# A change to a kernel

A Trainium2 kernel in raw Bass for eight cores. Each change is traced through the code before it is run; then its result is given, and at the end why.

## The inputs

From the reference program:

~~~python
kernel_name = 'mk_recurrent_d1_jaxref_r8_241f96'
_drawn_inputs = setup_inputs
def setup_inputs(seed: int=0):
    np.random.seed(seed)
    _w = jnp.asarray
    def _L0_attn_setup():
        import jax, jax.numpy as jnp
        import numpy as np
        H = 512
        D = H // 4
        key = jax.random.key(seed)
        k1, k2, k3, k4, k5 = jax.random.split(key, 5)
        x = jax.random.normal(k1, (4, 512, H), dtype=jnp.float32)
        s_in = 1.0 / np.sqrt(H)
        Wqkv = jax.random.normal(k2, (H, 3 * D), dtype=jnp.float32) * s_in
        bqkv = jax.random.normal(k3, (3 * D,), dtype=jnp.float32) * 0.01
        Wo = jax.random.normal(k4, (D, H), dtype=jnp.float32) * (1.0 / np.sqrt(D))
        bo = jax.random.normal(k5, (H,), dtype=jnp.float32) * 0.01
        return {'x': x, 'Wqkv': Wqkv, 'bqkv': bqkv, 'Wo': Wo, 'bo': bo}
    _L0_attn_in = _L0_attn_setup()
    def _L0_ffn_setup():
        import jax, jax.numpy as jnp
        import numpy as np
        H = 512
        I = 1792
        G = 128
        def dequant(q, s, g=G):
            O, In = q.shape
            return (q.reshape(O, In // g, g).astype(s.dtype) * s[:, :, None]).reshape(O, In)
        key = jax.random.key(seed)
        ks = jax.random.split(key, 7)
        x = jax.random.normal(ks[0], (2, 256, H), dtype=jnp.float32)
        def mk_qlinear(kq, ksc, out_d, in_d):
            q = jax.random.randint(kq, (out_d, in_d), -8, 8, dtype=jnp.int32)
            s = jax.random.uniform(ksc, (out_d, in_d // G), dtype=jnp.float32, minval=0.005, maxval=0.02)
            return (q, s)
        gate_q, gate_s = mk_qlinear(ks[1], ks[2], I, H)
        up_q, up_s = mk_qlinear(ks[3], ks[4], I, H)
        down_q, down_s = mk_qlinear(ks[5], ks[6], H, I)
        return {'x': x, 'gate_q': gate_q, 'gate_s': gate_s, 'up_q': up_q, 'up_s': up_s, 'down_q': down_q, 'down_s': down_s}
    _L0_ffn_in = _L0_ffn_setup()
    _d = {'L0_attn_x': _L0_attn_in['x'], 'L0_attn_Wqkv': _L0_attn_in['Wqkv'], 'L0_attn_bqkv': _L0_attn_in['bqkv'], 'L0_attn_Wo': _L0_attn_in['Wo'], 'L0_attn_bo': _L0_attn_in['bo'], 'L0_ffn_gate_q': _L0_ffn_in['gate_q'], 'L0_ffn_gate_s': _L0_ffn_in['gate_s'], 'L0_ffn_up_q': _L0_ffn_in['up_q'], 'L0_ffn_up_s': _L0_ffn_in['up_s'], 'L0_ffn_down_q': _L0_ffn_in['down_q'], 'L0_ffn_down_s': _L0_ffn_in['down_s']}
    _x0 = _d['L0_attn_x']
    _d['L0_attn_x'] = jax.random.normal(jax.random.fold_in(jax.random.key(seed), 1), (1, 2048, 512), dtype=_x0.dtype)
    del _x0
    return _d
def setup_inputs(seed=0):
    import zlib
    import numpy as np
    out = dict(_drawn_inputs(seed))
    spreads = {}
    factors = {'L0_attn_bo': 2.688}
    for name, (base, spread) in spreads.items():
        noise = np.random.default_rng([zlib.crc32(name.encode()), seed]).standard_normal(out[name].shape)
        drawn = base * np.exp(spread * noise) if base else spread * noise
        out[name] = jnp.asarray(drawn.astype(out[name].dtype))
    for name, factor in factors.items():
        out[name] = (out[name] * factor).astype(out[name].dtype)
    return out
~~~

## The kernel

This version passes the check below. Parts that the changes do not touch are left out, as marked.

~~~python
from contextlib import ExitStack
import concourse.bass as bass
from concourse import mybir
F32 = mybir.dt.float32
F16 = mybir.dt.float16
BF16 = mybir.dt.bfloat16
I32 = mybir.dt.int32
ALU = mybir.AluOpType
ACT = mybir.ActivationFunctionType
AX_X = mybir.AxisListType.X
AX_XY = mybir.AxisListType.XY
CORES = 8
P = 128
ROWS = 2048
OWN = ROWS // CORES
HID = 512
D = HID // 4
INNER = 1792
LN_EPS = 1e-5
HT = HID // P
OT = INNER // P
RT = ROWS // P
QT = OWN // P
BANK = 512
GROUPS = ((0, 2), (2, 4), (4, 8), (8, 12), (12, 16))
NG = len(GROUPS)
# ... lines 27 to 29 left out
PAIRS = OT // 2
GATE_AT = 0
UP_AT = GATE_AT + OT * HT
DOWN_AT = UP_AT + OT * HT
BO_AT = DOWN_AT + HT * OT
# ... lines 35 to 44 left out
INVERSE_BITS = float((127 + 127) << 23)
SPLITS = ((0, 0), (0, 1), (1, 0))
POOL_LAST, DVE_LAST = (0, 1), (2, 3)
P_RING = 4
S_RING = 5
PV_LAG = 4
H_RING = 3
Y_RING = 4
# ... lines 53 to 58 stand in the diff
    def down(tile):
        return [("y", tile, j) for j in range(HT)]
    steps = []
    for u in range(PAIRS):
        gu = gate_up(u)
        if u == 0:
            steps.append(gu)
        elif u == 1:
            steps.append(gu + down(0) + down(1))
# ... lines 68 to 95 stand in the diff
    return kind != "y" and tile in POOL_ADDS and at == HT - 1
def both_added(tile):
# ... lines 98 to 104 stand in the diff
        gate16 = sb("gate16", [P, HT, INNER], F16)
        up16 = sb("up16", [P, HT, INNER], F16)
        down16 = sb("down16", [P, OT, HID], F16)
        cols = sb("cols", [P, COLUMNS], F32)
        gate_col = cols[:, GATE_AT:UP_AT].rearrange("p (o g) -> p o g", g=HT)
        up_col = cols[:, UP_AT:DOWN_AT].rearrange("p (o g) -> p o g", g=HT)
        down_col = cols[:, DOWN_AT:BO_AT].rearrange("p (j t) -> p j t", t=OT)
        bo_col = cols[:, BO_AT:BQKV_AT]
        bqkv_col = cols[:, BQKV_AT:COLUMNS]
        gate_dq = sb("gate_dq", [P, OT, HT], F32)
        up_dq = sb("up_dq", [P, OT, HT], F32)
        down_dq = sb("down_dq", [P, HT, OT], F32)
# ... lines 117 to 121 left out
        ident = sb("ident", [P, P], F32)
# ... lines 123 to 132 left out
        unfit = sb("unfit", [P, 4], F32)
# ... lines 134 to 138 left out
        xnT = sb("xnT", [P, 2, HT, ROWS], F16)
        bn6 = sb("bn6", [P, RT, 6], F32)
        mean_var = sb("mean_var", [P, RT, 2], F32)
        var_eps = sb("var_eps", [P, RT], F32)
        minus_mean = sb("minus_mean", [P, RT], F32)
        minus_half = sb("minus_half", [P, RT], F32)
        x_add = sb("x_add", [P, RT], F32)
# ... lines 146 to 152 stand in the diff
        q16 = sb("q16", [P, 2, OWN], F16)
        k16 = sb("k16", [P, 2, ROWS], F16)
        v16 = sb("v16", [P, 2, RT, D + 1], F16)
        max_parts = sb("max_parts", [P, QT, NG], F32)
        max_col = sb("max_col", [P, QT], F32)
        max_less = sb("max_less", [P, QT], F32)
        neg_max = sb("neg_max", [P, OWN], F16)
# ... lines 160 to 165 left out
        g32 = sb("g32", [P, G_RING, 2, OWN], F32)
        u32 = sb("u32", [P, G_RING, 2, OWN], F32)
        silu32 = sb("silu32", [P, 2, OWN], F32)
        h32 = sb("h32", [P, 2, 2, OWN], F32)
        h16 = sb("h16", [P, H_RING, 2, 2, OWN], F16)
        y_part = sb("y_part", [P, Y_RING, HT, OWN], F32)
        bank = [ctx.enter_context(nc.psum_tensor(f"bank{b}", [P, BANK], F32)) for b in range(8)]
        k_ps, v_ps, max_ps, q_ps = bank[2], bank[3], bank[4:6], bank[6]
# ... lines 174 to 179 stand in the diff
            rstd_ready xn_ready xn_act_ready xn_transposed xn_hi_ready xn_lo_ready q_product
            k_product v_product q32_ready k32_ready q_hi_ready q_lo_ready
# ... lines 182 to 189 stand in the diff
        def drained(item):
            if drained_by_vector(item):
                return s["dve_drained"], DVE_ITEMS.index(item) + 1
            return s["act_drained"], ACT_ITEMS.index(item) + 1
        def produced(item):
            return s["ffn_product"], FFN_ITEMS.index(item) // 2 + 1
        def ffn_out(item):
            pair, half = divmod(FFN_ITEMS.index(item), 2)
            held = ffn_ps[(pair - AHEAD) % F_RING]
            if pair < AHEAD:
                held = bank[7] if pair % 2 == 0 else bank[6] if pair < EARLY else bank[5]
            return held[:, half * OWN:(half + 1) * OWN]
        def silu_of(u):
# ... lines 203 to 208 stand in the diff
            return bank[xT_at(t)].rearrange("p (i r) -> p i r", r=P)
        def early(pair):
            return FFN_ITEMS[2 * pair:2 * pair + 2]
        def tiles_of(c):
            return range(*GROUPS[c])
        def rows_of(c):
            return slice(GROUPS[c][0] * P, GROUPS[c][1] * P)
# ... lines 216 to 219 left out
        outv = outT.rearrange("(j p) r -> p j r", p=P)
        block = ctx.enter_context(nc.Block())
        @block.sync
        def _(sp):
            xv = x.rearrange("(t p) h -> p t h", p=P)
            for c in range(NG):
                t0, t1 = GROUPS[c]
# ... lines 227 to 232 stand in the diff
            sp.wait_ge(s["out_stored"], 16 * (1 + len(DVE_LAST)))
        @block.gpsimd
        def _(pool):
            nc.gpsimd.memset(ones16[:], 1.0).then_inc(s["ones_ready"], 1)
            nc.gpsimd.memset(ones_rows[:], 1.0).then_inc(s["ones_ready"], 1)
            nc.gpsimd.memset(ident[:], 0.0).then_inc(s["ident_zeroed"], 1)
            nc.gpsimd.memset(shift_up[:], float(2 ** SHIFT_EXP)).then_inc(s["consts_ready"], 1)
# ... lines 240 to 246 left out
            nc.gpsimd.memset(ysum[:], 0.0).then_inc(s["ysum_zeroed"], 1)
# ... lines 248 to 252 left out
            def scale_w(m):
                part = slice(m * D, (m + 1) * D)
                pool.wait_ge(s["fit_ready"], 1)
                nc.gpsimd.tensor_scalar(wqkv32[:, :, part], wqkv32[:, :, part], fit[:, 0:1], 0.0,
                                        ALU.mult, ALU.add).then_inc(s["w_scaled"], 1)
            def w_lo(m, n):
# ... lines 259 to 261 left out
                nc.gpsimd.tensor_tensor(wqkv16[:, 1, :, part], wqkv32[:, :, part],
                                        wqkv16[:, 0, :, part], ALU.subtract).then_inc(s["wqv_ready"], 1)
# ... lines 264 to 290 left out
            def add_y(tile):
                js = [j for j in range(HT) if not drained_by_vector(("y", tile, j))]
                pool.wait_ge(*drained(("y", tile, js[-1])))
                if tile == 0:
                    pool.wait_ge(s["ysum_zeroed"], 1)
                else:
                    pool.wait_ge(s["y_added"], tile)
                nc.gpsimd.tensor_tensor(ysum[:, js[0]:], ysum[:, js[0]:],
                                        y_part[:, tile % Y_RING, js[0]:], ALU.add
                                        ).then_inc(s["y_added"], 1)
            def h_lo(u):
                pool.wait_ge(s["h_hi_ready"], u + 1)
                nc.gpsimd.tensor_tensor(h16[:, u % H_RING, 1], h32[:, u % 2], h16[:, u % H_RING, 0],
                                        ALU.subtract).then_inc(s["h_lo_ready"], 1)
            def add_gate_up(tile):
                for n, (kind, dst) in enumerate((("g", g32), ("u", u32))):
                    pool.wait_ge(*drained((kind, tile, HT - 1)))
                    pool.wait_ge(*drained((kind, tile, HT - 2)))
                    nc.gpsimd.tensor_tensor(dst[:, tile // 2 % G_RING, tile % 2, :],
                                            dst[:, tile // 2 % G_RING, tile % 2, :],
                                            y_part[:, tile % Y_RING, n, :], ALU.add
                                            ).then_inc(s["gu_added"], 1)
# ... lines 313 to 340 left out
            for u in range(MAIN, len(FFN_STEPS)):
                if u == MAIN:
                    add_gate_up(FIRST_Y)
                if u < PAIRS:
                    h_lo(u - 1)
# ... lines 346 to 352 stand in the diff
            pool.wait_ge(s["final_silu"], j1)
            pool.wait_ge(s["attn_stored"], j1)
            nc.gpsimd.tensor_tensor(ysum[:, j0:j1], ysum[:, j0:j1], attnT[:, j0:j1], ALU.mult
                                    ).then_inc(s["final_pool_scaled"], 1)
            pool.wait_ge(s["final_pool_scaled"], 1)
            nc.gpsimd.tensor_tensor(x_res[:, j0:j1], ysum[:, j0:j1], x_res[:, j0:j1], ALU.add
                                    ).then_inc(s["final_pool_ready"], 1)
        @block.scalar
        def _(act):
            act.dma_start(wqkv32[:], wqkv.rearrange("(i p) f -> p i f", p=P)
                          ).then_inc(s["weights_landed"], 16)
            act.dma_start(cols[:], columns).then_inc(s["scales_landed"], 16)
# ... lines 365 to 369 left out
            def w_hi(m):
                part = slice(m * D, (m + 1) * D)
                if m == 1:
                    nc.scalar.activation(wqkv16[:, 0, :, part], wqkv32[:, :, part], ACT.Copy,
                                         scale=fit[:, 0:1]).then_inc(s["w_hi_ready"], 1)
# ... lines 375 to 378 left out
            def store_q():
                act.wait_ge(s["q_product"], 1)
                args = dict(scale=qkv_unscale[:, 0:1], bias=bqkv_sc[:, 0:1])
# ... lines 382 to 385 left out
            def store_k_hi(c):
                act.wait_ge(s["k_product"], c + 1)
                nc.scalar.activation(k16[:, 0, rows_of(c)], k_ps[:, 0:width(c)], ACT.Identity,
                                     scale=qkv_unscale[:, 0:1], bias=bqkv_sc[:, 1:2]
                                     ).then_inc(s["k_hi_ready"], 1)
            def store_k32(c):
                if c >= 2:
                    act.wait_ge(s["k_lo_ready"], c - 1)
                nc.scalar.activation(k32[:, c % 2, 0:width(c)], k_ps[:, 0:width(c)], ACT.Identity,
                                     scale=qkv_unscale[:, 0:1], bias=bqkv_sc[:, 1:2]
                                     ).then_inc(s["k32_ready"], 1)
            def store_v(c):
                act.wait_ge(s["v_product"], c + 1)
                nc.scalar.activation(v16[:, 0, GROUPS[c][0]:GROUPS[c][1], 0:D],
                                     v_ps[:, 0:width(c)].rearrange("p (t d) -> p t d", d=D), ACT.Copy,
                                     scale=qkv_unscale[:, 0:1]).then_inc(s["v_hi_ready"], 1)
            def normalise(t):
                act.wait_ge(s["rstd_ready"], group_of(t) + 1)
                nc.scalar.activation(x_rows[:, t, :], x_rows[:, t, :], ACT.Identity,
                                     scale=x_mul[:, t:t + 1], bias=x_add[:, t:t + 1]
                                     ).then_inc(s["xn_act_ready"], 1)
            def drain(item):
                kind, tile, at = item
                act.wait_ge(*produced(item))
                if kind == "y":
                    if tile >= Y_RING:
                        act.wait_ge(s["y_added"], tile - Y_RING + 1)
                    if tile in POOL_ADDS:
                        act.wait_ge(s["gu_added"], both_added(tile))
                    dst, scale = y_part[:, tile % Y_RING, at, :], down_dq[:, at, tile:tile + 1]
                elif added_by_pool(item):
                    if tile >= Y_RING:
                        act.wait_ge(s["y_added"], tile - Y_RING + 1)
                    dst, scale = ((y_part[:, tile % Y_RING, 0, :], gate_dq) if kind == "g" else
                                  (y_part[:, tile % Y_RING, 1, :], up_dq))
                    scale = scale[:, tile, at:at + 1]
                else:
                    if tile // 2 >= G_RING:
                        act.wait_ge(s["h_ready"], tile // 2 - G_RING + 1)
                    dst = (g32 if kind == "g" else u32)[:, tile // 2 % G_RING, tile % 2, :]
                    scale = (gate_dq if kind == "g" else up_dq)[:, tile, at:at + 1]
# ... lines 427 to 440 left out
            def h_hi(u):
                act.wait_ge(s["h_ready"], u + 1)
                if u >= H_RING:
                    act.wait_ge(*produced(("y", 2 * (u - H_RING) + 1, HT - 1)))
                nc.scalar.activation(h16[:, u % H_RING, 0], h32[:, u % 2], ACT.Copy
                                     ).then_inc(s["h_hi_ready"], 1)
# ... lines 447 to 510 left out
            def store_attention(j):
                act.wait_ge(s["attn_product"], j + 1)
                src = (tail_ps, o_ps)[j // 2][:, (j % 2) * OWN:(j % 2 + 1) * OWN]
                nc.scalar.activation(attnT[:, j, :], src, ACT.Identity, scale=attn_unscale[:, 0:1],
                                     bias=bo_col[:, j:j + 1]).then_inc(s["attn_stored"], 1)
            u_last = PAIRS - 1
            def last_silu(b):
                act.wait_ge(*drained(("g", 2 * u_last + b, HT - 1)))
                act.wait_ge(s["h_ready"], u_last)
                nc.scalar.activation(silu_of(u_last)[:, b], g32[:, u_last % G_RING, b], ACT.Silu
                                     ).then_inc(s["silu_done"], 1)
            def last_h_hi(b):
                act.wait_ge(s["h_ready"], u_last + b + 1)
                act.wait_ge(*produced(("y", 2 * (u_last - H_RING) + 1, HT - 1)))
                nc.scalar.activation(h16[:, u_last % H_RING, 0, b], h32[:, u_last % 2, b], ACT.Copy
                                     ).then_inc(s["h_hi_ready"], 1)
            for u in range(MAIN, len(FFN_STEPS)):
                for n, item in enumerate(i for i in FFN_STEPS[u] if not drained_by_vector(i)):
                    if n == 2 and u < PAIRS:
# ... lines 530 to 552 stand in the diff
        @block.vector
        def _(dve):
            small = [0]
            def chain(op):
                small[0] += 1
                op.then_inc(s["dve_small"], 1)
                dve.wait_ge(s["dve_small"], small[0])
# ... lines 560 to 566 left out
            def moments(c):
                dve.wait_ge(s["stats_ready"], c + 1)
                for t in tiles_of(c):
                    last = nc.vector.bn_aggr(mean_var[:, t, :], bn6[:, t, :])
                last.then_inc(s["moments_ready"], 1)
# ... lines 572 to 589 left out
            def split_v(c):
                dve.wait_ge(s["v_hi_ready"], c + 1)
                t0, t1 = GROUPS[c]
                nc.vector.scalar_tensor_tensor(v16[:, 1, t0:t1, 0:D],
                                               v_ps[:, 0:width(c)].rearrange("p (t d) -> p t d", d=D),
                                               qkv_unscale[:, 0:1], v16[:, 0, t0:t1, 0:D],
                                               ALU.mult, ALU.subtract).then_inc(s["v_lo_ready"], 1)
# ... lines 597 to 602 left out
            def reduce_scores(c):
                for qt in range(QT):
                    item = c * QT + qt
                    dve.wait_ge(s["max_product"], item + 1)
                    nc.vector.reduce_max(max_parts[:, qt, c:c + 1], max_ps[item % 2][:, 0:width(c)], AX_X
                                         ).then_inc(s["max_reduced"], 1)
# ... lines 609 to 635 stand in the diff
                    dve.wait_ge(s["gu_added"], both_added(2 * u))
                if 2 * u + 1 in POOL_ADDS:
                    dve.wait_ge(s["gu_added"], both_added(2 * u + 1))
                else:
                    dve.wait_ge(*drained(("u", 2 * u + 1, HT - 1)))
                if u >= 2:
                    dve.wait_ge(s["h_lo_ready"], u - 1)
                nc.vector.tensor_tensor(h32[:, u % 2], silu_of(u), u32[:, u % G_RING], ALU.mult
                                        ).then_inc(s["h_ready"], 1)
# ... lines 645 to 663 left out
            nc.vector.reduce_max(row_max[:], turned_ps[0:4, :], AX_X).then_inc(s["row_max_ready"], 1)
# ... lines 665 to 676 left out
            powers_of_two(slice(0, 3)).then_inc(s["fit_ready"], 1)
# ... lines 678 to 720 left out
            dve.wait_ge(s["max_reduced"], NG * QT)
            nc.vector.reduce_max(max_col[:], max_parts[:], AX_X).then_inc(s["max_done"], 1)
            dve.wait_ge(s["max_done"], 1)
            nc.vector.tensor_scalar(max_less[:], max_col[:], shift_less[:, 0:1], -(2.0 ** -SHIFT_EXP),
                                    ALU.subtract, ALU.mult).then_inc(s["max_moved"], 1)
            dve.wait_ge(s["max_moved"], 1)
            for qt in range(QT):
                last = nc.vector.tensor_scalar(neg_max[:, qt * P:(qt + 1) * P], ident[:],
                                               max_less[:, qt:qt + 1], None, ALU.mult)
            last.then_inc(s["shift_ready"], 1)
            def fit_wo():
                dve.wait_ge(s["wo_absmax_spread"], 1)
                chain(nc.vector.tensor_copy(bound[:, 3:4], spread_ps[:, 0:1]))
                powers_of_two(slice(3, 4)).then_inc(s["wo_fit_ready"], 1)
                dve.wait_ge(s["wo_fit_ready"], 1)
                chain(nc.vector.tensor_scalar(unfit[:, 3:4].bitcast(I32), fit[:, 3:4].bitcast(I32), -1.0,
                                              INVERSE_BITS, ALU.mult, ALU.add))
                nc.vector.tensor_tensor(attn_unscale[:], unfit[:, 3:4], unfit[:, 1:2], ALU.mult)
            def wo_lo():
# ... lines 740 to 745 stand in the diff
            split_v(4)
            for kp in range(KP):
                if kp < 3:
# ... lines 749 to 751 left out
                nc.vector.tensor_tensor(p16[:, kp % P_RING, 1], scores_of(kp),
                                        p16[:, kp % P_RING, 0], ALU.subtract
                                        ).then_inc(s["p_lo_ready"], 1)
# ... lines 755 to 764 stand in the diff
                nc.vector.reciprocal(inv_sum[:], sums[:, :, D]).then_inc(s["sum_inverted"], 1)
                dve.wait_ge(s["sum_inverted"], 1)
                for qt in range(QT):
                    last = nc.vector.tensor_scalar(o_norm[:, qt, :], sums[:, qt, 0:D],
                                                   inv_sum[:, qt:qt + 1], None, ALU.mult)
                last.then_inc(s["o_scaled"], 1)
            def split_o():
                dve.wait_ge(s["o_hi_ready"], 1)
# ... lines 773 to 783 stand in the diff
                dve.wait_ge(*drained(("u", 2 * u_last + b, HT - 1)))
                dve.wait_ge(s["h_lo_ready"], u_last - 1)
                nc.vector.tensor_tensor(h32[:, u_last % 2, b], silu_of(u_last)[:, b], u32[:, u_last % G_RING, b],
                                        ALU.mult).then_inc(s["h_ready"], 1)
            def last_h_lo(b):
                dve.wait_ge(s["h_hi_ready"], u_last + b + 1)
                nc.vector.tensor_tensor(h16[:, u_last % H_RING, 1, b], h32[:, u_last % 2, b],
                                        h16[:, u_last % H_RING, 0, b], ALU.subtract
                                        ).then_inc(s["last_h_lo_ready"], 1)
            for u in range(MAIN, len(FFN_STEPS)):
                for n, item in enumerate(i for i in FFN_STEPS[u] if drained_by_vector(i)):
                    if u == MAIN and n == 5:
                        normalise_o()
                    if n == (4 if u == MAIN else 3) and u < PAIRS:
# ... lines 798 to 821 stand in the diff
            def transpose_xn(t):
                if t in ACT_NORMALISES:
                    pe.wait_ge(s["xn_act_ready"], ACT_NORMALISES.index(t) + 1)
                else:
                    pe.wait_ge(s["xn_ready"], POOL_NORMALISES.index(t) + 1)
# ... lines 827 to 829 left out
                for i in range(HT):
                    last = nc.tensor.transpose(bank[xT_at(t)][:, i * P:(i + 1) * P],
                                               x_rows[:, t, i * P:(i + 1) * P], ident[:])
                last.then_inc(s["xn_transposed"], 1)
# ... lines 834 to 843 left out
                                 ).then_inc(s["absmax_spread"], 1)
            def turn_wo_absmax():
                pe.wait_ge(s["max_reduced"], QT * NG)
# ... lines 847 to 852 stand in the diff
                                 ).then_inc(s["wo_absmax_spread"], 1)
            def project(out, w0, rows):
                for i in range(HT):
                    for w, a in SPLITS:
                        last = nc.tensor.matmul(out, wqkv16[:, w, i, w0:w0 + D], xnT[:, a, i, rows],
                                                start=(i == 0 and (w, a) == (0, 0)),
                                                stop=(i == HT - 1 and (w, a) == (1, 0)))
                return last
            def project_q():
                pe.wait_ge(s["wqv_ready"], 1)
                project(q_ps[:, 0:OWN], 0, slice(0, OWN)).then_inc(s["q_product"], 1)
# ... lines 864 to 870 left out
            def project_v(c, tiles):
# ... lines 872 to 876 left out
                for t in tiles:
                    n = t - GROUPS[c][0]
                    for i in range(HT):
                        for a, w in SPLITS:
                            last = nc.tensor.matmul(v_ps[:, n * D:(n + 1) * D],
# ... lines 882 to 885 left out
                if tiles[-1] == GROUPS[c][1] - 1:
                    last.then_inc(s["v_product"], 1)
            def max_scores(c):
# ... lines 889 to 892 left out
                for qt in range(QT):
                    item = c * QT + qt
                    if item >= 2:
                        pe.wait_ge(s["max_reduced"], item - 1)
# ... lines 897 to 899 left out
            def wait_for_pair(pair):
                for item in FFN_ITEMS[2 * pair:2 * pair + 2]:
                    pe.wait_ge(*drained(item))
            def ffn_product(item):
                kind, tile, at = item
                n = FFN_ITEMS.index(item)
                pair = n // 2
                if n % 2 == 0:
# ... lines 908 to 910 left out
                        pe.wait_ge(s["up_landed"], 16)
                    elif pair == 1:
                        pe.wait_ge(s["q32_ready"], 1)
# ... lines 914 to 919 stand in the diff
                        if pair == AHEAD:
                            pe.wait_ge(s["gate_rest_landed"], 16)
                            pe.wait_ge(s["up_rest_landed"], 16)
                        pe.wait_ge(s["p_lo_ready"], KP - S_RING + 1 + pair - AHEAD)
# ... lines 924 to 933 stand in the diff
                    if kind == "y":
                        w = down16[:, tile, at * P:(at + 1) * P]
                        moving = h16[:, tile // 2 % H_RING, part, tile % 2, :]
                    else:
                        w = (gate16 if kind == "g" else up16)[:, at, tile * P:(tile + 1) * P]
                        moving = xnT[:, part, at, 0:OWN]
# ... lines 940 to 945 stand in the diff
            pe.wait_ge(s["ones_ready"], 2)
            keep_busy(WARM)
            pe.wait_ge(s["ident_ready"], 1)
# ... lines 949 to 993 left out
            def scores(kp):
                if kp == 0:
                    pe.wait_ge(s["k_lo_ready"], NG)
# ... lines 997 to 1009 left out
            def subtract_maximum(kp):
# ... lines 1011 to 1013 left out
                for b in range(2):
                    last = nc.tensor.matmul(score_ps[kp % S_RING][:, b * OWN:(b + 1) * OWN], shift_up[:],
                                            neg_max[:], start=False, stop=(b == 1))
                last.then_inc(s["score_product"], 1)
            def weighted_values(kp):
                if kp == 0:
                    pe.wait_ge(s["v_ones_ready"], 2)
                    pe.wait_ge(s["v_lo_ready"], NG)
                    wait_for_pair(EARLY - 1)
                pe.wait_ge(s["p_lo_ready"], kp + 1)
                for b in range(2):
                    for qt in range(QT):
                        for n, (w, a) in enumerate(SPLITS):
                            last = nc.tensor.matmul(o_ps[:, qt * (D + 1):(qt + 1) * (D + 1)],
# ... lines 1028 to 1032 left out
                last.then_inc(s["pv_product"], 1)
            def transpose_o():
                pe.wait_ge(s["o_scaled"], 1)
                wait_for_pair(AHEAD - 2)
                for qt in range(QT):
                    last = nc.tensor.transpose(tail_ps[:, qt * P:(qt + 1) * P], o_norm[:, qt, :], ident[:])
                last.then_inc(s["o_transposed"], 1)
            def attention_out():
                pe.wait_ge(s["wo_ready"], 1)
                pe.wait_ge(s["o_lo_ready"], 1)
                for j in range(HT):
                    out = (tail_ps, o_ps)[j // 2][:, (j % 2) * OWN:(j % 2 + 1) * OWN]
                    for n, (a, b) in enumerate(SPLITS):
                        last = nc.tensor.matmul(out, wo16[:, a, j * P:(j + 1) * P], o16[:, b, :],
                                                start=(n == 0), stop=(n == 2))
                    last.then_inc(s["attn_product"], 1)
            for kp in range(3):
                scores(kp)
                early_product(10 + kp)
            for kp in range(KP):
                if kp >= 3:
                    scores(kp)
# ... lines 1055 to 1060 stand in the diff
                    early_product(EARLY + kp - (KP - 3))
                if kp == PV_LAG:
                    spread_wo_absmax()
                if kp >= PV_LAG:
                    weighted_values(kp - PV_LAG)
            made = 2 * AHEAD
            for kp in range(KP - PV_LAG, KP):
# ... lines 1068 to 1070 left out
                if kp < KP - 1:
                    ffn_product(FFN_ITEMS[made])
                    ffn_product(FFN_ITEMS[made + 1])
                    made += 2
            for n, item in enumerate(FFN_ITEMS):
                if n >= made:
                    ffn_product(item)
                if n == 2 * AHEAD + 17:
# ... lines 1079 to 1084 stand in the diff
    import concourse.bacc as bacc
    from concourse.bass_utils import run_bass_kernel_spmd
    def columns(a, width):
        a = np.asarray(a).reshape(-1, P, width)
# ... lines 1089 to 1102 left out
    for core in range(CORES):
        r0 = core * OWN
        own_first = np.concatenate([x[r0:], x[:r0]])
        maps.append({"x": np.ascontiguousarray(own_first),
                     "xT": np.ascontiguousarray(x[r0:r0 + OWN].T), **shared})
# ... lines 1108 to 1115 stand in the diff
~~~

## The check

Each version is built for the chip and then run in the instruction-level simulator with its race detector on. The run must end, and the outputs must be finite and agree with the reference within bounds. A version can fail by a data race, a semaphore race, a deadlock, NaN or inf, wrong values, a read of memory that it has not written, or a refusal by the build. The simulator fills memory that was never written with NaN and refuses most reads of bytes that still belong to an earlier tile.

## Change 1, to the kernel above

~~~diff
--- before.py
+++ after.py
@@ -53,6 +53,10 @@
 G_RING = 3
 F_RING = 5
 WARM = 80
+WHOLE_FROM = 8
+WHOLE = OT - WHOLE_FROM
+DOWN_EXP = 10
+DOWN_BITS = float((127 + DOWN_EXP + 127) << 23)
 def ffn_items():
     def gate_up(u):
         return [(kind, 2 * u + b, g) for b in range(2) for g in range(HT) for kind in "gu"]
@@ -68,28 +72,22 @@
         elif u == 2:
             steps.append(gu)
         else:
-            ys = down(2 * u - 4) + down(2 * u - 3)
-            if u < PAIRS - 1:
-                steps.append([item for n in range(HT) for item in gu[4 * n:4 * n + 4] + ys[2 * n:2 * n + 2]])
-            else:
-                steps.append(gu[:4] + ys[:2] + gu[4:8] + ys[2:4] + gu[8:] + ys[4:])
-    steps.append(down(OT - 4) + down(OT - 3))
-    last = down(OT - 2) + down(OT - 1)
-    last.sort(key=lambda item: item[2] // 2)
-    steps.append(last)
+            ys = [item for tile in (2 * u - 4, 2 * u - 3) if tile < WHOLE_FROM for item in down(tile)]
+            steps.append([item for n in range(HT) for item in gu[4 * n:4 * n + 4] + ys[2 * n:2 * n + 2]])
     return steps
 FFN_STEPS = ffn_items()
 FFN_ITEMS = [item for step in FFN_STEPS for item in step]
-APART_Y = (9, 10, 11, 12)
 FIRST_Y = 4
 EARLY = FIRST_Y * HT
 POOL_ADDS = (0, 1, 2, 4, 5)
 AHEAD = EARLY + HT
 MAIN = 2
+SCALE_AT = {MAIN: (2, 8), MAIN + 1: (5, 10), MAIN + 2: (5,)}
+SCALE_ORDER = [(u, n) for u in SCALE_AT for n in SCALE_AT[u]]
 def drained_by_vector(item):
     kind, tile, at = item
     if kind == "y":
-        return tile == OT - 1 or (tile in APART_Y and at < 2)
+        return False
     return 0 < at < (HT - 1 if tile in POOL_ADDS else HT)
 def added_by_pool(item):
     kind, tile, at = item
@@ -98,7 +96,7 @@
     return 2 * POOL_ADDS.index(tile) + 2
 DVE_ITEMS = [i for i in FFN_ITEMS if drained_by_vector(i)]
 ACT_ITEMS = [i for i in FFN_ITEMS if not drained_by_vector(i)]
-def build(nc, x, xT, wqkv, wo, columns, gate_q, up_q, down_q, outT):
+def build(nc, x, xT, wqkv, wo, columns, gate_q, up_q, down_q, down_rows, outT):
     with ExitStack() as ctx:
         def sb(name, shape, dt, scope=ctx):
             return scope.enter_context(nc.sbuf_tensor(name, shape, dt))
@@ -146,7 +144,15 @@
         x_mul = sb("x_mul", [P, RT], F32)
         attnT = sb("attnT", [P, HT, OWN], F32)
         ysum = sb("ysum", [P, HT, OWN], F32)
-        ysum_apart = sb("ysum_apart", [P, 2, OWN], F32)
+        down_max = sb("down_max", [P, HT], F32)
+        down_fit = sb("down_fit", [P, HT], F32)
+        down_unfit = sb("down_unfit", [P, HT], F32)
+        y_scale = sb("y_scale", [P, HT], F32)
+        down_sc = sb("down_sc", [P, WHOLE, HT], F32)
+        rows_hi = sb("rows_hi", [WHOLE * HT, P], BF16)
+        rows_lo = sb("rows_lo", [WHOLE * HT, P], F16)
+        down_hi = sb("down_hi", [P, WHOLE, HID], BF16)
+        down_lo = sb("down_lo", [P, WHOLE, HID], F16)
         x_res = sb("x_res", [P, HT, OWN], F32)
         q32 = sb("q32", [P, OWN], F32)
         k32 = sb("k32", [P, 2, BANK], F32)
@@ -174,6 +180,7 @@
         score_ps, o_ps, tail_ps = bank[0:S_RING], bank[6], bank[7]
         turned_ps, spread_ps = bank[5][:, 0:P], bank[5][:, P:P + 4]
         ffn_ps, silu_ps = (bank[3], bank[4], bank[0], bank[1], bank[2]), bank[5]
+        y_ps, rows_ps, last_ps = bank[6:8], bank[5][0:WHOLE * HT, 2 * P:3 * P], bank[4]
         names = """weights_landed wo_landed scales_landed residual_landed gate_landed up_landed gate_rest_landed up_rest_landed
             down_landed out_stored ident_zeroed ident_ready ones_ready v_ones_ready consts_ready absmax_ready absmax_turned row_max_ready row_diag_ready absmax_spread wo_absmax_ready wo_absmax_turned wo_max_ready wo_absmax_spread fit_ready wo_fit_ready w_scaled w_hi_ready wk_ready wqv_ready
             wo_hi_ready wo_ready qkv_scales_ready scales_ready stats_ready moments_ready var_ready mul_ready half_ready
@@ -182,8 +189,8 @@
             k_hi_ready k_lo_ready v_hi_ready v_lo_ready max_product max_reduced max_done max_moved
             shift_ready score_product exp_done p_hi_ready p_lo_ready pv_product
             sum_inverted o_scaled o_transposed o_hi_ready o_lo_ready
-            attn_product attn_stored last_h_lo_ready dve_small ysum_zeroed ffn_product dve_drained act_drained
-            gu_added y_joined silu_done h_ready h_hi_ready h_lo_ready y_added final_silu final_scaled
+            attn_product attn_stored last_h_lo_ready down_scaled down_turned rows_hi_ready rows_lo_ready rows_hi_stored rows_lo_stored down_hi_landed down_lo_landed down_lo_made down_hi_made whole_product y_done y_joined dve_small ysum_zeroed ffn_product dve_drained act_drained
+            gu_added silu_done h_ready h_hi_ready h_lo_ready y_added final_silu final_scaled
             final_ready final_pool_scaled final_pool_ready""".split()
         s = {n: ctx.enter_context(nc.semaphore(n)) for n in names}
         x_landed = [ctx.enter_context(nc.semaphore(f"x_landed_{c}")) for c in range(NG)]
@@ -203,6 +210,8 @@
             return silu_ps.rearrange("p (b r) -> p b r", r=OWN) if u else silu32[:]
         def scores_of(kp):
             return score_ps[kp % S_RING].rearrange("p (k q) -> p k q", q=OWN)
+        def last_silu_at(j):
+            return ysum[:, j, :] if j in POOL_LAST else last_ps[:, (j % 2) * OWN:(j % 2 + 1) * OWN]
         def xT_at(t):
             return (0, 1, 7)[t % 3] if t < GROUPS[3][0] else t % 2
         def xT_ps(t):
@@ -227,6 +236,18 @@
                 sp.dma_start(x_rows[:, t0:t1, :], xv[:, t0:t1, :]).then_inc(x_landed[c], 16)
             sp.dma_start(wo32[:], wo).then_inc(s["wo_landed"], 16)
             sp.dma_start(x_res[:], xT.rearrange("(j p) r -> p j r", p=P)).then_inc(s["residual_landed"], 16)
+            sp.wait_ge(s["rows_hi_ready"], 1)
+            sp.dma_start(down_rows[0].bitcast(BF16), rows_hi[:]).then_inc(s["rows_hi_stored"], 16)
+            sp.wait_ge(s["rows_lo_ready"], 1)
+            sp.dma_start(down_rows[1], rows_lo[:]).then_inc(s["rows_lo_stored"], 16)
+            sp.wait_ge(s["rows_hi_stored"], 16)
+            sp.dma_start(down_hi[:].rearrange("p t h -> p (t h)"),
+                         down_rows[0].bitcast(BF16).rearrange("k p -> (k p)").partition_broadcast(P)
+                         ).then_inc(s["down_hi_landed"], 16)
+            sp.wait_ge(s["rows_lo_stored"], 16)
+            sp.dma_start(down_lo[:].rearrange("p t h -> p (t h)"),
+                         down_rows[1].rearrange("k p -> (k p)").partition_broadcast(P)
+                         ).then_inc(s["down_lo_landed"], 16)
             for n, j in enumerate(DVE_LAST):
                 sp.wait_ge(s["final_ready"], n + 1)
                 sp.dma_start(outv[:, j, :], x_res[:, j, :]).then_inc(s["out_stored"], 16)
@@ -346,7 +367,7 @@
                 if u == MAIN:
                     add_gate_up(FIRST_Y + 1)
                 for tile in (2 * u - 4, 2 * u - 3):
-                    if u > MAIN and not drained_by_vector(("y", tile, HT - 1)):
+                    if u > MAIN and tile < WHOLE_FROM:
                         add_y(tile)
             pool.wait_ge(s["residual_landed"], 16)
             j0, j1 = POOL_LAST[0], POOL_LAST[-1] + 1
@@ -530,23 +551,18 @@
                         silu(u - 1)
                     if n == 6 and u < PAIRS:
                         h_hi(u - 1)
-                    if n == 8 and u == u_last:
-                        last_silu(0)
-                    if n == 2 and u == u_last + 1:
-                        last_h_hi(1)
+                    if n % 3 == 1 and u == MAIN + 2:
+                        store_attention(n // 3)
                     drain(item)
                 if u == MAIN:
                     o_hi()
-                if u == u_last:
-                    last_h_hi(0)
-                    last_silu(1)
-                if u == u_last + 1:
-                    for j in range(HT - 1):
-                        store_attention(j)
-            store_attention(HT - 1)
+            h_hi(u_last - 1)
+            for b in range(2):
+                last_silu(b)
+                last_h_hi(b)
             for j in range(HT):
-                act.wait_ge(*drained(("y", OT - 1, j)))
-                nc.scalar.activation(ysum[:, j, :], ysum[:, j, :], ACT.Silu).then_inc(s["final_silu"], 1)
+                act.wait_ge(s["y_joined"], j + 1)
+                nc.scalar.activation(last_silu_at(j), ysum[:, j, :], ACT.Silu).then_inc(s["final_silu"], 1)
             j0, j1 = POOL_LAST[0], POOL_LAST[-1] + 1
             act.wait_ge(s["final_pool_ready"], 1)
             act.dma_start(outv[:, j0:j1, :], x_res[:, j0:j1, :]).then_inc(s["out_stored"], 16)
@@ -609,27 +625,42 @@
             def accumulate(item):
                 kind, tile, at = item
                 dve.wait_ge(*produced(item))
-                if kind == "y":
-                    scale = down_dq[:, at, tile:tile + 1]
-                    if tile in APART_Y and at < 2:
-                        dst = ysum_apart[:, at, :]
-                        if tile == APART_Y[0]:
-                            nc.vector.tensor_scalar(dst, ffn_out(item), scale, None, ALU.mult
-                                                    ).then_inc(s["dve_drained"], 1)
-                            return
-                        dve.wait_ge(*drained(("y", APART_Y[APART_Y.index(tile) - 1], at)))
-                    else:
-                        dst = ysum[:, at, :]
-                        if at < 2:
-                            dve.wait_ge(s["y_joined"], 1)
-                        else:
-                            dve.wait_ge(s["y_added"], tile)
-                else:
-                    dve.wait_ge(*drained((kind, tile, at - 1)))
-                    dst = (g32 if kind == "g" else u32)[:, tile // 2 % G_RING, tile % 2, :]
-                    scale = (gate_dq if kind == "g" else up_dq)[:, tile, at:at + 1]
+                dve.wait_ge(*drained((kind, tile, at - 1)))
+                dst = (g32 if kind == "g" else u32)[:, tile // 2 % G_RING, tile % 2, :]
+                scale = (gate_dq if kind == "g" else up_dq)[:, tile, at:at + 1]
                 nc.vector.scalar_tensor_tensor(dst, ffn_out(item), scale, dst, ALU.mult, ALU.add
                                                ).then_inc(s["dve_drained"], 1)
+            def scale_down():
+                chain(nc.vector.reduce_max(down_max[:], down_col, AX_X, apply_absolute_value=True))
+                chain(nc.vector.tensor_scalar(down_max[:], down_max[:], 2.0 ** -60, None, ALU.max))
+                chain(nc.vector.tensor_scalar(down_fit[:].bitcast(I32), down_max[:].bitcast(I32),
+                                              0x7F800000, None, ALU.bitwise_and))
+                chain(nc.vector.tensor_scalar(down_fit[:].bitcast(I32), down_fit[:].bitcast(I32), -1.0,
+                                              DOWN_BITS, ALU.mult, ALU.add))
+                for j in range(HT):
+                    last = nc.vector.tensor_scalar(down_sc[:, :, j], down_col[:, j, WHOLE_FROM:],
+                                                   down_fit[:, j:j + 1], None, ALU.mult)
+                last.then_inc(s["down_scaled"], 1)
+                chain(nc.vector.tensor_scalar(down_unfit[:].bitcast(I32), down_fit[:].bitcast(I32), -1.0,
+                                              INVERSE_BITS, ALU.mult, ALU.add))
+                nc.vector.tensor_scalar(y_scale[:], down_unfit[:], unfit[:, 2:3], None, ALU.mult)
+            def split_rows():
+                dve.wait_ge(s["down_turned"], 1)
+                nc.vector.tensor_copy(rows_hi[:], rows_ps).then_inc(s["rows_hi_ready"], 1)
+                dve.wait_ge(s["rows_hi_ready"], 1)
+                nc.vector.tensor_tensor(rows_lo[:], rows_ps, rows_hi[:], ALU.subtract
+                                        ).then_inc(s["rows_lo_ready"], 1)
+            def scale_whole(tile):
+                n = tile - WHOLE_FROM
+                if n == 0:
+                    dve.wait_ge(s["down_landed"], 16)
+                    dve.wait_ge(s["down_hi_landed"], 16)
+                    dve.wait_ge(s["down_lo_landed"], 16)
+                nc.vector.tensor_tensor(down_lo[:, n, :], down16[:, tile, :], down_lo[:, n, :], ALU.mult
+                                        ).then_inc(s["down_lo_made"], 1)
+                dve.wait_ge(s["down_lo_made"], n + 1)
+                nc.vector.tensor_tensor(down16[:, tile, :], down16[:, tile, :], down_hi[:, n, :], ALU.mult
+                                        ).then_inc(s["down_hi_made"], 1)
             def make_h(u):
                 dve.wait_ge(s["silu_done"], u + 1)
                 if 2 * u in POOL_ADDS:
@@ -740,6 +771,7 @@
                 dve.wait_ge(s["wo_hi_ready"], 1)
                 nc.vector.scalar_tensor_tensor(wo16[:, 1, :], wo32[:], fit[:, 3:4], wo16[:, 0, :],
                                                ALU.mult, ALU.subtract).then_inc(s["wo_ready"], 1)
+            scale_down()
             accumulate_early(9)
             accumulate_early(10)
             make_h(0)
@@ -755,10 +787,14 @@
                 if kp == 0:
                     dve.wait_ge(s["wo_absmax_turned"], 1)
                     nc.vector.reduce_max(wo_max[:], turned_ps[0:1, :], AX_X).then_inc(s["wo_max_ready"], 1)
+                if kp == 1:
+                    split_rows()
                 if kp == 3:
                     fit_wo()
                 if kp == 6:
                     wo_lo()
+                if kp == 7:
+                    scale_whole(WHOLE_FROM)
             def normalise_o():
                 sums = o_ps[:, 0:QT * (D + 1)].rearrange("p (q e) -> p q e", e=D + 1)
                 dve.wait_ge(s["pv_product"], KP)
@@ -773,11 +809,12 @@
                 nc.vector.scalar_tensor_tensor(o16[:, 1, :], tail_ps[:, 0:OWN], bqkv_sc[:, 2:3],
                                                o16[:, 0, :], ALU.add, ALU.subtract
                                                ).then_inc(s["o_lo_ready"], 1)
-            def join_y():
-                dve.wait_ge(s["y_added"], APART_Y[0])
-                dve.wait_ge(*drained(("y", APART_Y[-1], 1)))
-                nc.vector.tensor_tensor(ysum[:, 0:2], ysum[:, 0:2], ysum_apart[:], ALU.add
-                                        ).then_inc(s["y_joined"], 1)
+            def join_y(j):
+                dve.wait_ge(s["y_added"], WHOLE_FROM)
+                dve.wait_ge(s["y_done"], j // 2 + 1)
+                nc.vector.scalar_tensor_tensor(ysum[:, j, :], y_ps[j // 2][:, (j % 2) * OWN:(j % 2 + 1) * OWN],
+                                               y_scale[:, j:j + 1], ysum[:, j, :], ALU.mult, ALU.add
+                                               ).then_inc(s["y_joined"], 1)
             u_last = PAIRS - 1
             def make_last_h(b):
                 dve.wait_ge(s["silu_done"], u_last + b + 1)
@@ -798,24 +835,24 @@
                         make_h(u - 1)
                     if u == MAIN + 1 and n == 0:
                         split_o()
-                    if u == u_last and n == 9:
+                    if u == u_last and n == 8:
                         make_last_h(0)
-                    if u == u_last + 1 and n == 2:
-                        last_h_lo(1)
                     accumulate(item)
-                    if item == ("y", APART_Y[-1], 1):
-                        join_y()
-                if u == u_last:
-                    last_h_lo(0)
-                    make_last_h(1)
+                    if n in SCALE_AT.get(u, ()):
+                        scale_whole(SCALE_ORDER.index((u, n)) + WHOLE_FROM + 1)
+            last_h_lo(0)
+            make_last_h(1)
+            last_h_lo(1)
+            for j in range(HT):
+                join_y(j)
             for n, j in enumerate(DVE_LAST):
                 dve.wait_ge(s["final_silu"], j + 1)
                 dve.wait_ge(s["attn_stored"], j + 1)
-                nc.vector.tensor_tensor(ysum[:, j, :], ysum[:, j, :], attnT[:, j, :], ALU.mult
+                nc.vector.tensor_tensor(last_silu_at(j), last_silu_at(j), attnT[:, j, :], ALU.mult
                                         ).then_inc(s["final_scaled"], 1)
                 dve.wait_ge(s["residual_landed"], 16)
                 dve.wait_ge(s["final_scaled"], n + 1)
-                nc.vector.tensor_tensor(x_res[:, j, :], ysum[:, j, :], x_res[:, j, :], ALU.add
+                nc.vector.tensor_tensor(x_res[:, j, :], last_silu_at(j), x_res[:, j, :], ALU.add
                                         ).then_inc(s["final_ready"], 1)
         @block.tensor
         def _(pe):
@@ -847,6 +884,10 @@
                 pe.wait_ge(s["wo_absmax_ready"], 1)
                 nc.tensor.transpose(turned_ps[0:1, :], absmax[:, 4:5], ident[:]
                                     ).then_inc(s["wo_absmax_turned"], 1)
+            def turn_down():
+                pe.wait_ge(s["down_scaled"], 1)
+                nc.tensor.transpose(rows_ps, down_sc[:].rearrange("p t j -> p (t j)"), ident[:]
+                                    ).then_inc(s["down_turned"], 1)
             def spread_wo_absmax():
                 pe.wait_ge(s["wo_max_ready"], 1)
                 nc.tensor.matmul(spread_ps[:, 0:1], ones_rows[0:1, :], wo_max[:], start=True, stop=True
@@ -914,6 +955,7 @@
                     elif pair == EARLY + 1:
                         pe.wait_ge(s["max_reduced"], QT * NG)
                         pe.wait_ge(s["wo_fit_ready"], 1)
+                        pe.wait_ge(s["rows_lo_ready"], 1)
                     elif pair < AHEAD:
                         wait_for_pair(pair - 2)
                     elif pair < AHEAD + F_RING:
@@ -924,10 +966,7 @@
                     else:
                         wait_for_pair(pair - F_RING)
                 if kind == "y":
-                    if tile // 2 == PAIRS - 1:
-                        pe.wait_ge(s["last_h_lo_ready"], tile % 2 + 1)
-                    else:
-                        pe.wait_ge(s["h_lo_ready"], tile // 2 + 1)
+                    pe.wait_ge(s["h_lo_ready"], tile // 2 + 1)
                     if tile == 0 and at == 0:
                         pe.wait_ge(s["down_landed"], 16)
                 for part in range(2):
@@ -940,6 +979,25 @@
                     last = nc.tensor.matmul(ffn_out(item), w, moving, start=(part == 0), stop=(part == 1))
                 if n % 2:
                     last.then_inc(s["ffn_product"], 1)
+            def whole_down(tile, j):
+                if tile == WHOLE_FROM and j == 0:
+                    pe.wait_ge(s["attn_stored"], HT)
+                if j == 0:
+                    if tile // 2 == PAIRS - 1:
+                        pe.wait_ge(s["last_h_lo_ready"], tile % 2 + 1)
+                    else:
+                        pe.wait_ge(s["h_lo_ready"], tile // 2 + 1)
+                    pe.wait_ge(s["down_hi_made"], tile - WHOLE_FROM + 1)
+                columns = slice(j * P, (j + 1) * P)
+                parts = ((down16[:, tile, columns], 0), (down16[:, tile, columns], 1),
+                         (down_lo[:, tile - WHOLE_FROM, columns], 0))
+                for n, (w, a) in enumerate(parts):
+                    last = nc.tensor.matmul(y_ps[j // 2][:, (j % 2) * OWN:(j % 2 + 1) * OWN], w,
+                                            h16[:, tile // 2 % H_RING, a, tile % 2, :],
+                                            start=(tile == WHOLE_FROM and j % 2 == 0 and n == 0),
+                                            stop=(tile == OT - 1 and j % 2 == 1 and n == 2))
+                if tile == OT - 1 and j % 2 == 1:
+                    last.then_inc(s["y_done"], 1)
             def early_product(pair):
                 for item in early(pair):
                     ffn_product(item)
@@ -1055,6 +1113,7 @@
                 subtract_maximum(kp)
                 if kp == 0:
                     turn_wo_absmax()
+                    turn_down()
                 if kp < 3:
                     early_product(13 + kp)
                 if kp >= KP - 3:
@@ -1079,6 +1138,16 @@
                     transpose_o()
                 if n == 2 * AHEAD + 27:
                     attention_out()
+                left = len(FFN_ITEMS) - 1 - n
+                if left < 16 and n % 2:
+                    whole_down(WHOLE_FROM + 1 - left // 8, HT - 1 - left // 2 % HT)
+            for tile in range(WHOLE_FROM + 2, OT - 2):
+                for j in range(HT):
+                    whole_down(tile, j)
+            for half in range(2):
+                for tile in (OT - 2, OT - 1):
+                    for j in (2 * half, 2 * half + 1):
+                        whole_down(tile, j)
 def kernel(L0_attn_x, L0_attn_Wqkv, L0_attn_bqkv, L0_attn_Wo, L0_attn_bo, L0_ffn_gate_q,
            L0_ffn_gate_s, L0_ffn_up_q, L0_ffn_up_s, L0_ffn_down_q, L0_ffn_down_s):
     import numpy as np
@@ -1108,8 +1177,9 @@
     nc = bacc.Bacc("TRN2", target_bir_lowering=False, num_devices=CORES)
     args = [nc.dram_tensor(name, a.shape, mybir.dt.from_np(a.dtype), kind="ExternalInput").ap()
             for name, a in maps[0].items()]
+    down_rows = nc.dram_tensor("down_rows", (2, WHOLE * HT, P), F16, kind="Internal").ap()
     out = nc.dram_tensor("outT", (HID, OWN), F32, kind="ExternalOutput").ap()
-    build(nc, *args, out)
+    build(nc, *args, down_rows, out)
     result = run_bass_kernel_spmd(nc, maps, core_ids=list(range(CORES)))
     rows = [np.asarray(result.results[core]["outT"]).T for core in range(CORES)]
     return np.concatenate(rows)[None]
~~~

### Trace

1. The diff, in order.
- Constants: WHOLE_FROM = 8, WHOLE = 14 - 8 = 6, DOWN_EXP, DOWN_BITS.
- `ffn_items`: y items only for tiles 0..7; the two trailing steps are gone.
- `SCALE_AT`, `SCALE_ORDER` are new; `drained_by_vector` is False for y.
- `build` gains `down_rows`, an internal DRAM tensor.
- SBUF: `ysum_apart` out; `down_max`..`down_lo` in. PSUM: `y_ps` banks 6 and 7, `rows_ps` in bank 5, `last_ps` bank 4. Semaphores are added; `last_silu_at` is new.
- SP: rows stored to DRAM, then broadcast back.
- Pool: `add_y` only for tile < 8.
- ACT: `store_attention` moves into step 4; the tail is rewritten.
- DVE: `accumulate` loses y; `scale_down`, `split_rows`, `scale_whole`, `join_y(j)` arrive; the main loop calls `scale_whole` from `SCALE_AT`; the tail is rewritten.
- PE: `turn_down`, `whole_down`, a wait on rows_lo_ready at pair 17, interleaving in the final loop.

2. Step sizes. gu has 16 items per u. Step 0: 16. Step 1: 16 + 8 = 24. Step 2: 16 (`elif u == 2: steps.append(gu)`). Steps 3, 4, 5: tiles (2,3), (4,5), (6,7), 24 each. Step 6: tiles 8 and 9 are excluded, 16. Total 144 items, 72 pairs, with len(FFN_STEPS) = 7. 2 * AHEAD = 40 is the first item of step 2, so the early/main division is still aligned.

3. Does `store_attention(n // 3)` run exactly four times? Step 4 holds tiles 8 and 9, not in POOL_ADDS, so the vector engine drains at = 1, 2, 3: 12 items. ACT has 4 at=0 items plus 8 y items = 12, n = 0..11. `n % 3 == 1` gives n = 1, 4, 7, 10 and j = 0..3. `attention_out` is issued after item 67, in step 3, and so precedes these stores' needs. The counts match.

4. Does ACT lose an `h_hi`? In step 6 ACT has only the 4 at=0 items, so n == 6 is never reached and h_hi(5) is not issued there. The line `h_hi(u_last - 1)` after the loop issues it. silu(5) comes at n = 2, which exists. `last_h_hi` waits on y tile 7, still present. Pool's loop reaches u = 6 and does h_lo(5). This closes.

5. `whole_down` order in the final loop. For odd n, left = 14, 12, 10, 8 gives tile 8, j = 0, 1, 2, 3; left = 6, 4, 2, 0 gives tile 9, j = 0..3. Start is set for tile 8 at j = 0 (bank 6) and j = 2 (bank 7), the first write in each bank. By the Trainium skill's PSUM page, start clears the bits of the whole bank and later matmuls overwrite where clear, so j = 1 and j = 3 begin correctly. Both banks held attention output, and `pe.wait_ge(s["attn_stored"], HT)` releases them.

6. Row path: `down_sc` [128, 6, 4] is transposed to `rows_ps` [24, 128], columns 256..383 of bank 5. `rows_hi` and `rows_lo` are [24, 128] on the same partitions. The 24 * 128 = 3072 elements fill `down_hi`'s 6 * 512 in k = t*4+j order, which is column order t, j, p. Each store waits for its producer, and each load waits for its store at 16. The values are written before being read.

7. Could bank 5 be hit by PE and DVE together? `turn_down` directly follows `turn_wo_absmax` on PE, and waits only for down_scaled. DVE's `reduce_max(wo_max[:], turned_ps[0:1, :], ...)` starts on wo_absmax_turned. No line orders it against `turn_down`, which writes other columns of the same bank and quadrant. Likewise `spread_wo_absmax` waits for wo_max_ready but not rows_lo_ready. The skill's PSUM page calls overlap in time there a collision. Bytes do not overlap; whether accesses meet depends on timing. It stays a possible fault, as does ACT writing j = 3 of bank 4 beside DVE's work on j = 2.

8. Now the DVE schedule of `scale_whole`. SCALE_AT = {2: (2, 8), 3: (5, 10), 4: (5,)}, so SCALE_ORDER is [(2,2), (2,8), (3,5), (3,10), (4,5)] and the tiles are 9, 10, 11, 12, 13. Tile 8 comes from `if kp == 7`. Is every index n reached by `enumerate(i for i in FFN_STEPS[u] if drained_by_vector(i))`?
- u = 2: tiles 4 and 5, both in POOL_ADDS = (0, 1, 2, 4, 5). `0 < at < HT - 1` keeps at = 1, 2. That is 2 tiles * 2 kinds * 2 = 8 items, n = 0..7. The index 8 does not occur.
- u = 3: tiles 6 and 7, not in POOL_ADDS: 12 items, n = 0..11; 5 and 10 occur.
- u = 4: 12 items; 5 occurs.
So `scale_whole(10)` is never issued.

9. Could another line scale tile 10 or increment `down_lo_made`? The printed increments are the one in `scale_whole` only, and its calls are the kp == 7 one and the loop one. The left-out DVE lines lie before these calls, in the early parts; the main loop is mostly printed, and nothing shows another call.

10. The wait values. `dve.wait_ge(s["down_lo_made"], n + 1)` uses n = tile - 8.
- tile 8: wait 1, value 1.
- tile 9 (u=2, n=2): wait 2, value 2.
- tile 11 (u=3, n=5): n = 3, wait 4. Increments so far are tiles 8, 9 and 11: value 3.
The next increment can only come from DVE itself, later in its own stream, so DVE stops at step 3 for ever.

11. What follows: DVE drains nothing past item 5 of step 3, so ACT's h work and PE's `wait_for_pair` stall too. Pool waits on ACT, and SP waits for final_ready. Had DVE gone on, `whole_down(13)` would want down_hi_made 6 against five increments.

12. Weighing. The bank 5 neighbours in step 7 are possible collisions depending on timing, and they occur earlier in the run. The missing fourth `down_lo_made` holds on every schedule. The forecast is that DVE waits for 4 while the semaphore can reach only 3, and the kernel hangs.

Verdict before the run: it deadlocks (chance of passing: 4 in 100).

### Result

The version failed with a data race.

~~~text
PsumBankConflict: PSUM bank conflict (core 0): DVE READ(bank5) and the earlier PE WRITE(bank5) both use PSUM bank 5, partitions 0-31, and nothing orders them: the earlier instruction is PE instruction #557 and engine DVE is only synchronized with PE instructions through #534.
Prior Instruction I-1810 :  PE Matmult wait:S[wo_max_ready]>=1 out=[dt.float32@bank5_set+128:[[512, 128], [1, 1]]] in=[dt.float32@wo_max_set:[[1, 1], [1, 1]], dt.float32@ones_rows_set:[[128, 1], [1, 128]]] start_tensor_calc=True stop_tensor_calc=True tile_size=(32, 128) tile_position=(0, 0)  update:S[wo_absmax_spread]++1
Current Instruction I-855 : DVE TensorCopy wait:S[down_turned]>=1 out=[dt.bfloat16@rows_hi_set:[[128, 24], [1, 128]]] in=[dt.float32@bank5_set+256:[[512, 24], [1, 128]]]  update:S[rows_hi_ready]++1
~~~

## Trying a fix

Step 7 found this: PE #557 is the `spread_wo_absmax` write of bank 5, the DVE read is `split_rows`, and DVE knows PE only through #534. `rows_lo_ready` must precede the spread. Step 8's unreachable index 8 and step 7's bank 4 neighbours are mended too.

~~~diff
--- before.py
+++ after.py
@@ -83,5 +83,5 @@
 AHEAD = EARLY + HT
 MAIN = 2
-SCALE_AT = {MAIN: (2, 8), MAIN + 1: (5, 10), MAIN + 2: (5,)}
+SCALE_AT = {MAIN: (2, 7), MAIN + 1: (5, 10), MAIN + 2: (5,)}
 SCALE_ORDER = [(u, n) for u in SCALE_AT for n in SCALE_AT[u]]
 def drained_by_vector(item):
@@ -847,5 +847,5 @@
                 join_y(j)
             for n, j in enumerate(DVE_LAST):
-                dve.wait_ge(s["final_silu"], j + 1)
+                dve.wait_ge(s["final_silu"], HT)
                 dve.wait_ge(s["attn_stored"], j + 1)
                 nc.vector.tensor_tensor(last_silu_at(j), last_silu_at(j), attnT[:, j, :], ALU.mult
@@ -890,4 +890,5 @@
                                     ).then_inc(s["down_turned"], 1)
             def spread_wo_absmax():
+                pe.wait_ge(s["rows_lo_ready"], 1)
                 pe.wait_ge(s["wo_max_ready"], 1)
                 nc.tensor.matmul(spread_ps[:, 0:1], ones_rows[0:1, :], wo_max[:], start=True, stop=True
~~~

DVE reaches `split_rows` at kp 1, while PE spreads at kp 4 and DVE needs that spread only at kp 3, so no cycle forms. Index 7 is the last of eight items, giving all six scalings. Waiting for all four `final_silu` counts parts ACT from DVE on bank 4. `turn_down` beside the `wo_max` read is likely ordered by an early product. Left-out lines and values never reached remain the risk. Chance of passing: 82 in 100.

The patched version passed the check.

The pass confirms that all six `scale_whole` calls are reached and that no race is reported; the patched version was not run on a chip. The new wait cures the reported fault. The `final_silu` wait gives up the overlap of ACT's j = 3 with DVE's j = 2; neither it nor index 7 was tested alone. The patch adds no order between `turn_down` and the `wo_max` read, so the pass also shows that something already orders that pair; that it is an early product is a guess at left-out lines.

## Why change 1 failed

The deciding rule is the message's: two engines in one PSUM bank and partition group need an order, whatever the columns. The Trainium skill's PSUM page agrees that such accesses collide when they meet, and that readers mostly get wrong data. A chip is exposed whenever the two overlap; not run.

Before the change these lines formed one chain: turn, DVE's maximum, spread, DVE's copy in `fit_wo`. Each link had its semaphore, and bank 5 held no second small result beside them. `rows_ps` added a reader outside that chain.

The second fault needs no message: a semaphore wait can end only if enough increments precede it. With index 8 never met, `scale_whole(11)` waits for four increments of `down_lo_made` and its own is the third.

The trace in hindsight. Step 7 found the cause, but called it "a possible fault" dependent on timing, and step 12 ranked it below the hang. The checker asks whether anything orders the pair, so an unordered pair is enough and no overlap in time is needed. Step 7's first pair was judged wrongly: it said that no line orders DVE's `wo_max` read against `turn_down`, yet the patched version leaves that pair as it was and passes, so an order exists, probably through left-out lines. Step 7 also did not follow the DVE order, `wo_max_ready` at kp == 0 and `split_rows` at kp == 1, against PE's spread at kp == 4, well before DVE's main loop.

The count in steps 8 to 10 stands. That hang is real in the code but was not reached, since the race report came first. The bank 4 suspicion also stands: in the failing version no printed wait holds ACT's write of j = 3 behind DVE's work on j = 2. The patched version mends both, and its pass shows neither failure.

To carry over. When a new tile is placed in a PSUM bank that already serves other small results, list every access by two engines to that bank and quadrant and name the wait, or the chain of waits, that orders each pair, even for disjoint columns. Treat a pair that nothing orders as certain for this checker, and rank it by its place in the program against any later hang.
